# A change to a kernel

A Trainium2 kernel in raw Bass. Each change is traced through the code before it is run; then its result is given, and at the end why.

## The inputs

From the reference program:

~~~python
kernel_name = 'mk_conv_preact_d2_conv_nchw64_r2_4a0ae2'
~~~

The reference program's inputs, by name, type and shape:

~~~text
x: float32 [16, 32, 112, 112]
L1_conv_gn1_w: float32 [32]
L1_conv_gn1_b: float32 [32]
L1_conv_conv1_w: float32 [32, 33, 3, 3]
L1_conv_conv1_b: float32 [32]
L1_conv_gn2_w: float32 [32]
L1_conv_gn2_b: float32 [32]
L1_conv_conv2_w: float32 [32, 33, 3, 3]
L1_conv_conv2_b: float32 [32]
L1_conv_gn3_w: float32 [32]
L1_conv_gn3_b: float32 [32]
~~~

## The kernel

This version passes the check below. Parts that the changes do not touch are left out, as marked.

~~~python
from contextlib import ExitStack
import numpy as np
import concourse.bass as bass
from concourse import mybir
F32 = mybir.dt.float32
F16 = mybir.dt.float16
BF16 = mybir.dt.bfloat16
I32 = mybir.dt.int32
ALU = mybir.AluOpType
ACT = mybir.ActivationFunctionType
AX_X = mybir.AxisListType.X
RMAX = bass.bass_isa.ReduceOp.max
C = 32
H = 112
NA = H // 2
NB = NA + 1
P = NA + 1
HALF = NA // 2
AROWS = NA + 3
SLOTS = 2
STEPS = 6
DT = 1.0 / STEPS
EPS = 1e-5
R = 7
NP = 4
SEG = R * NA
BANK = 512
CQ = C // 2
NBATCH = CQ // 4
PIECE = CQ * H * H // 128
Z1, Z2, Y, IZ, IY, X0 = range(6)
MID, FOUR, FIVE, LAST_MID, LAST = range(5)
STATS = {
    MID: [(Z1, 0), (Z1, 1), (X0, 0), (Z2, 0), (Z2, 1)],
    FOUR: [(Z1, 0), (Z1, 1), (Z2, 0), (Z2, 1), (IZ, 0)],
    FIVE: [(Z1, 0), (IZ, 1), (Z1, 1), (IY, 0), (Z2, 0), (IY, 1), (Z2, 1)],
    LAST_MID: [(Z1, 0), (Z1, 1), (Z2, 0), (Z2, 1)],
    LAST: [(Z1, 0), (Z1, 1), (Z2, 0), (Z2, 1)],
}
POSTS = {
    MID: [(Z1, 0), (Z1, 1), (Z2, 0), (Y, 0), (Z2, 1), (Y, 1)],
    FOUR: [(Z1, 0), (Z1, 1), (Z2, 0), (Y, 0), (Z2, 1), (Y, 1), (IZ, 0)],
    FIVE: [(Z1, 0), (IZ, 1), (Z1, 1), (IY, 0), (Z2, 0), (IY, 1), (Z2, 1)],
    LAST_MID: [(Z1, 0), (Z1, 1), (Z2, 0), (Y, 0), (Z2, 1), (Y, 1)],
    LAST: [(Z1, 0), (Z1, 1), (Z2, 0), (Z2, 1)],
}
PRES = {MID: [(Z1, 0), (Z1, 1)],
        FOUR: [(Z1, 0), (Z1, 1), (IZ, 0)],
        FIVE: [(Z1, 0), (IZ, 1), (Z1, 1)],
        LAST_MID: [(Z1, 0), (Z1, 1)],
        LAST: [(Z1, 0), (Z1, 1)]}
NPOST = 4
NHALF_STEPS = 11
MEAN, E2, MS, ES, CYZ, VAR, VE, RSTD, SC, BI, T1, T2 = range(12)
NCOV = 4
HI_ACT, HI_DVE = 10, 6
G1, B1, G2, B2, G3, B3, CB1, CB2 = range(8)
LO_ROW = 32
# ... lines 59 to 64 stand in the diff
    k = np.arange(H)[:, None].astype(np.float64)
    m = np.arange(H)[None, :].astype(np.float64)
    d = np.cos(np.pi * (2.0 * m + 1.0) * k / (2.0 * H))
    scale = np.full((H, 1), np.sqrt(2.0 / H))
    scale[0, 0] = np.sqrt(1.0 / H)
    return (scale * d).astype(np.float32)
def constants():
    d = dct_matrix()
    dct = np.stack([d.T, d.T.reshape(H, NA, 2).transpose(0, 2, 1).reshape(H, H)], axis=1)
    p = np.arange(128)
    same = (p[:, None] % C == p[None, :] % C).astype(np.float32)
    mats = np.zeros((128, 3, 128), np.float32)
    mats[:, 0] = same / 4
    mats[:, 1] = same / (H * H)
    mats[:, 2] = 0.5 / H
    coef = np.zeros((128, 2, 4, 128), np.float32)
    for conv in range(2):
        for q in range(4):
            rx, ry = q // 2, q % 2
            top, left = ry == (1, 0)[conv], rx == 0
            for ky in range(3):
                for kx in range(3):
                    row = [0.0] * 8
                    if top and ky == 0:
                        row[0] = -1.0
                        row[1] = float(left and kx == 0)
                        row[2] = float(not left and kx == 2)
                    if not top and ky == 2:
                        row[3] = -1.0
                        row[4] = float(left and kx == 0)
                        row[5] = float(not left and kx == 2)
                    row[6] = -float(left and kx == 0)
                    row[7] = -float(not left and kx == 2)
                    coef[3 * ky + kx, conv, q, 0:8] = row
                    coef[3 * ky + kx, conv, q, LO_ROW:LO_ROW + 8] = row
    ind = np.zeros((128, RIM), np.float16)
    for base in (0, LO_ROW):
        for row, at in ((0, TOP), (3, BOTTOM)):
            ind[base + row, at:at + NA] = 1
            ind[base + row + 1, at] = 1
            ind[base + row + 2, at + NA - 1] = 1
        ind[base + 6:base + 8, COLUMN:] = 1
    return dct, mats, coef, ind
def build(nc, x, wt, w0, par, dct_c, mats_c, coef_c, ind_c, x1d, yd, out):
    B = x.shape[0]
    GROUPS = B // SLOTS
    NHALF = 2 * B
    HALVES = 2 * SLOTS
    with ExitStack() as ctx:
# ... lines 114 to 144 left out
        FIRST, SECOND = (xs[:], xn[:], x1s[:], bn0[:], m0[:]), (xsb, xnb, x1b, bn0b[:], m0b[:])
# ... lines 146 to 163 left out
        dps = pb("dps")
# ... lines 165 to 193 left out
        seam_copied = sem("seam_copied")
# ... lines 195 to 217 left out
        xn_done = sem("xn_done")
# ... lines 219 to 233 left out
        def events_before(table, first, g, s, kind):
            mid, four, five = (len(table[k]) for k in (MID, FOUR, FIVE))
# ... lines 236 to 240 left out
        def stats_before(g, s, kind):
            return events_before(STATS, HALVES + 2 * SLOTS, g, s, kind)
# ... lines 243 to 248 left out
        def tail_sum(engine, slot, k):
            def piece(t, at=0):
                return t[:, at:at + PIECE]
# ... lines 252 to 268 left out
        def grid_a_in_sbuf(t, q, n):
            at = (q ^ (2 * n)) * C
            return t[at:at + C, n * HALF * NA:(n + 1) * HALF * NA].rearrange("c (i j) -> c i j", j=NA)
# ... lines 272 to 281 left out
        def col(t, slot, kind, k, n=1):
# ... lines 283 to 285 left out
        def _(sp):
# ... lines 287 to 293 left out
            def load_half(index, n):
                sp.wait_ge(x1_done, NBATCH * n + 1)
                sp.dma_start(xs[:], x_half[bass.ds(index, 1)].rearrange("a h c w -> (a h) c w")).then_inc(xs_in, 16)
# ... lines 297 to 302 left out
            def store_half(n):
                sp.wait_ge(x1_done, NBATCH * (n + 1) + 1)
# ... lines 305 to 314 left out
            def last_piece(g, n):
                at = bass.ds((n + NHALF - HALVES) % NHALF, 1)
# ... lines 317 to 319 left out
                sp.dma_start(fin[:, 0, :], x1_piece[at].rearrange("a p n -> (a p) n")).then_inc(fin_in, 16)
                sp.dma_start(fin[:, 1, :], y_piece[at].rearrange("a p n -> (a p) n")).then_inc(fin_in, 16)
                sp.wait_ge(add_done, n + 2)
                sp.dma_start(out_piece[at].rearrange("a p n -> (a p) n"),
# ... lines 324 to 330 left out
            for image in range(SLOTS):
                for k in range(2):
                    sp.wait_ge(x1_done, NBATCH * (2 * image + k + 1) + 1)
# ... lines 334 to 393 left out
        def _(pool):
            def rsqrt(slot, kind, n):
                at = Y if kind == IY else kind
                pool.wait_ge(post_done, NPOST * n + 2)
                nc.gpsimd.tensor_tensor(col(small, slot, at, RSTD), col(small, slot, at, VE),
                                        half[:, 0:1], ALU.pow).then_inc(pow_done, 1)
            def wrap_rows(slot, c, wraps, pows):
                def row(q, i):
                    return hb[slot][q * C:(q + 1) * C, :, i * P + 1:i * P + 1 + NA]
                pool.wait_ge(pow_done, pows)
                pool.wait_ge(lo_done, NP * c + 1)
                pool.sem_inc(pool_gate, 1)
                nc.gpsimd.tensor_copy(row(0, NA), row(0, 0)).then_inc(wrap_copied, 1)
                pool.wait_ge(wrap_copied, 3 * wraps + 1)
                pool.sem_inc(pool_gate, 1)
                nc.gpsimd.tensor_copy(row(2, NA), row(2, 0)).then_inc(wrap_copied, 1)
                pool.wait_ge(wrap_copied, 3 * wraps + 2)
                pool.sem_inc(pool_gate, 1)
                nc.gpsimd.memset(row(0, 0), 0.0).then_inc(wrap_copied, 1)
                pool.wait_ge(wrap_copied, 3 * wraps + 3)
                pool.sem_inc(pool_gate, 1)
                nc.gpsimd.memset(row(2, 0), 0.0).then_inc(fix_done, 1)
                pool.wait_ge(fix_done, c + 1)
            def seam(slot, c, seams, pows):
                def row(p, idx):
                    return ha[slot][p * 64:(p + 1) * 64, :, idx * P + 1:idx * P + 1 + NA]
                pool.wait_ge(pow_done, pows)
                pool.wait_ge(lo_done, NP * c + 1)
                pool.sem_inc(pool_gate, 1)
                nc.gpsimd.tensor_copy(row(0, HALF + 1), row(1, HALF + 2)).then_inc(seam_copied, 1)
                pool.wait_ge(seam_copied, seams + 1)
                pool.sem_inc(pool_gate, 1)
                nc.gpsimd.tensor_copy(row(1, HALF + 1), row(0, HALF + 2)).then_inc(fix_done, 1)
                pool.wait_ge(fix_done, c + 1)
            def per_channel(v):
                return v.rearrange("p (c o) -> p c o", o=1).broadcast_to([H, CQ, H])
            def half_rsqrt(n, m):
                pool.wait_ge(s_m0, NHALF_STEPS * (n + 1))
                nc.gpsimd.tensor_tensor(m[:, 4, 0:CQ], m[:, 3, CQ:2 * CQ], half[0:H, :], ALU.pow).then_inc(pow0, 1)
            def normalise_half(n):
                pool.wait_ge(pow0, n + 1)
                nc.gpsimd.tensor_tensor(m0[:, 6, CQ:2 * CQ], m0[:, 6, 0:CQ], m0[:, 4, 0:CQ], ALU.mult
                                        ).then_inc(s_nb, 1)
                pool.wait_ge(s_nb, n - HALVES + 1)
                pool.sem_inc(pool_gate, 1)
                for c in range(CQ):
# ... lines 440 to 445 stand in the diff
                    pool.memset(hb[slot][:].bitcast(F32), 0.0).then_inc(pool_set, 1)
                pool.wait_ge(s_max, 1)
                for conv in range(2):
                    nc.gpsimd.partition_all_reduce(epsc[:, conv:conv + 1], small[:, 0, conv, 0:1], 128, RMAX
                                                   ).then_inc(pool_set, 1)
            pool.memset(half[:], -0.5).then_inc(pool_set, 1)
            pool.wait_ge(pool_set, 1)
            for image in range(SLOTS):
                half_rsqrt(2 * image, m0)
                nc.gpsimd.tensor_tensor(xn[:], xs[:], per_channel(m0[:, 2, 0:CQ]), ALU.subtract).then_inc(s_xn, 1)
                half_rsqrt(2 * image + 1, m0b)
                pool.wait_ge(s_xn, 2 * image + 1)
                nc.gpsimd.tensor_tensor(xn[:], xn[:], per_channel(m0[:, 4, 0:CQ]), ALU.mult).then_inc(s_xn, 1)
                if image == 0:
                    setup()
            pool.wait_ge(pool_set, 1 + 2 * SLOTS + 2)
            rsqrt(0, IZ, 0)
            rsqrt(0, IY, 1)
            seam(0, 0, 0, 2)
            rsqrt(1, IZ, 2)
            rsqrt(1, IY, 3)
            seam(1, 1, 1, 4)
            def step(g, s, kind):
                first = posts_before(g, s, kind)
                def rsqrt_of(what, slot):
                    n = first + POSTS[kind].index((what, slot))
                    rsqrt(slot, what, n)
                    return n + 1
                fixes = 2 * (STEPS * g + s)
                pows = rsqrt_of(Z1, 0)
                wrap_rows(0, conv_at(g, s, 1), fixes, pows)
                if kind == FIVE:
                    rsqrt_of(IZ, 1)
                pows = rsqrt_of(Z1, 1)
# ... lines 480 to 486 stand in the diff
                if kind == LAST:
# ... lines 488 to 493 stand in the diff
                    pows = rsqrt_of(Y, 1)
                seam(1, conv_at(g, s, 4), fixes + 3, pows)
                if kind == FOUR:
                    rsqrt_of(IZ, 0)
            with pool.Fori(0, GROUPS - 1) as g:
                with pool.Fori(0, HALVES) as s:
                    step(g, s, MID)
                step(g, 4, FOUR)
                step(g, 5, FIVE)
            with pool.Fori(0, STEPS - 1) as s:
                step(GROUPS - 1, s, LAST_MID)
            step(GROUPS - 1, 5, LAST)
            pool.wait_ge(x1_tail, 16 * HALVES)
            pool.wait_ge(y_tail[0], 32)
            for k in range(2):
                tail_sum(nc.gpsimd, 0, k)
        @block.scalar
        def _(act):
            def set_bias(conv, t, n):
                if isinstance(t, int):
                    bias, rim = cbias[:, conv, t:t + 1], rim_w[0:64, conv, t, :]
                else:
                    bias = cbias[:, conv, bass.ds(t, 1)]
                    rim = rim_w[0:64, conv, bass.ds(t, 1), :].rearrange("p a n -> p (a n)")
                nc.scalar.activation(bias_now[:, conv:conv + 1], bias, ACT.Identity).then_inc(bias_set, 1)
                nc.scalar.activation(rim_now[:, conv, :], rim, ACT.Identity).then_inc(bias_set, 1)
                act.wait_ge(bias_set, 2 * n + 2)
            def evacuate(slot, conv, phase, k, c):
                act.wait_ge(pair_done, NP * c + k + 1)
                at = 2 * BANK * PAIR_BANKS[phase][k]
                def move(dst, src, parts=slice(0, 128), **more):
                    return nc.scalar.activation(dst, src, ACT.Identity, bias=bias_now[parts, conv:conv + 1], **more)
                pair = cps[:, at:at + 2 * BANK].rearrange("p (n m) -> p n m", n=2)[:, :, 0:SEG]
                if conv == 1:
                    move(part(z[slot], k), pair, accum_out=zsum[:, slot, k, 0:1]).then_inc(evac_done, 1)
                    return
                if k == 0:
                    move(z[slot][:, 0:NA], cps[:, at:at + NA])
                    pair = cps[:, at + NA:at + 2 * BANK - NA].rearrange("p (n m) -> p n m", n=2)[:, :, 0:SEG]
                if k == NP - 1:
                    last = at + BANK + (R - 1) * NA
# ... lines 535 to 570 left out
            for n in range(HALVES):
                for b in range(NBATCH):
                    batch_copy(b, NBATCH * n + b, tps0)
# ... lines 574 to 588 left out
            def step(g, s, kind):
                yup = 2 * NP * (STEPS * g + s)
                sq = 2 * NP * (STEPS * g + s)
                hn = HALVES * (g + 1) + s
                sets = 1 + 2 * (STEPS * g + s)
                def posted(what, slot):
                    return NPOST * (posts_before(g, s, kind) + POSTS[kind].index((what, slot)) + 1)
                def final_state(slot, k):
                    act.wait_ge(yup_done, yup + NP * slot + 2 * k + 2)
                    act.wait_ge(post_done, posted(Z2, slot))
                    v = y[slot][:].rearrange("p (n m) -> p n m", n=2)[:, :, 2 * k * SEG:2 * (k + 1) * SEG]
                    nc.scalar.activation(v, v, ACT.Identity, bias=last_shift[:, slot:slot + 1]).then_inc(fin_done, 1)
                def state_part(slot, k, hi):
                    act.wait_ge(yup_done, yup + NP * slot + k + 1)
                    what = IY if kind == FIVE else Y
                    act.wait_ge(post_done, posted(what, slot))
                    activate(slot, what, k, hi)
                c = conv_at(g, s, 0)
                set_bias(1, s, sets)
                if kind == FIVE:
                    start_state(0, SLOTS * (g + 1), NPOST * (posts_before(g, 4, FOUR) + POSTS[FOUR].index((IZ, 0)) + 1))
# ... lines 610 to 625 left out
                activate(1, Z1, 0, False)
                squares(0, 0, c, sq + 0)
                activate(1, Z1, 1, False)
                evacuate(0, 1, 1, 1, c)
                activate(1, Z1, 2, False)
                squares(0, 1, c, sq + 1)
                evacuate(0, 1, 1, 2, c)
                activate(1, Z1, 3, False)
                evacuate(0, 1, 1, 3, c)
                squares(0, 2, c, sq + 2)
                squares(0, 3, c, sq + 3)
                if kind == FIVE:
                    start_squares(1, SLOTS * (g + 1) + 1, HALVES * (g + 1) + 1)
                c = conv_at(g, s, 2)
                if kind != LAST:
                    set_bias(0, s + 1 if kind != FIVE else 0, sets + 1)
                evacuate(1, 1, 2, 0, c)
                squares(1, 0, c, sq + 4)
                if kind != LAST:
                    state_part(0, 0, False)
                    state_part(0, 1, False)
                evacuate(1, 1, 2, 1, c)
                if kind != LAST:
                    state_part(0, 2, True)
                squares(1, 1, c, sq + 5)
                evacuate(1, 1, 2, 2, c)
                evacuate(1, 1, 2, 3, c)
                squares(1, 2, c, sq + 6)
                squares(1, 3, c, sq + 7)
                if kind != LAST:
                    state_part(0, 3, True)
                if kind in (FIVE, LAST):
                    final_state(0, 0)
                    final_state(0, 1)
                if kind == LAST:
                    final_state(1, 0)
                    final_state(1, 1)
                    return
                c = conv_at(g, s, 3)
                def copied(b):
                    if kind == MID:
# ... lines 667 to 682 stand in the diff
            with act.Fori(0, GROUPS - 1) as g:
                with act.Fori(0, HALVES) as s:
                    step(g, s, MID)
                step(g, 4, FOUR)
                step(g, 5, FIVE)
            with act.Fori(0, STEPS - 1) as s:
                step(GROUPS - 1, s, LAST_MID)
            step(GROUPS - 1, 5, LAST)
        @block.vector
        def _(dve):
            chain = [0]
            def link(ins):
                chain[0] += 1
                ins.then_inc(s_set, 1)
                dve.wait_ge(s_set, chain[0])
            def go(ins):
                chain[0] += 1
                ins.then_inc(s_set, 1)
            def settled():
                dve.wait_ge(s_set, chain[0])
            wsrc = z[0][:, 0:576].rearrange("p (v n) -> p v n", v=2)
            w0v = z[1][:, 0:256].rearrange("p (v n) -> p v n", v=2)
            wi = z[0][:, 1000:1576].rearrange("p (v n) -> p v n", v=2)
            sm = small[:, 1, :, :].rearrange("p a b -> p (a b)")
            scale = sm[:, 42:44]
            ab, neg, bound, fl, inv = sm[:, 0:8], sm[:, 8:16], sm[:, 16:18], sm[:, 18:20], sm[:, 20:22]
            mx, nmx = sm[:, 22:30], sm[:, 30:38]
            s_fl, s_inv = sm[:, 38:40], sm[:, 40:42]
            def setup_bounds():
                dve.wait_ge(setup_in, 16 * 7)
                go(nc.vector.tensor_scalar(gb[:, 4:5], prm[:, G3:G3 + 1], DT, None, ALU.mult))
                go(nc.vector.tensor_scalar(gb[:, 5:6], prm[:, B3:B3 + 1], DT, float(STEPS), ALU.mult, ALU.mult))
                link(nc.vector.tensor_scalar(neg, prm[:], -1.0, None, ALU.mult))
                link(nc.vector.tensor_tensor(ab, prm[:], neg, ALU.max))
                for conv, (gm, bt) in enumerate(((G1, B1), (G2, B2))):
                    go(nc.vector.tensor_scalar(bound[:, conv:conv + 1], ab[:, gm:gm + 1], float(H), ab[:, bt:bt + 1],
                                               ALU.mult, ALU.add))
                settled()
                power_of_two(bound, fl, inv)
                for conv, (gm, bt) in enumerate(((G1, B1), (G2, B2))):
                    for j in (0, 1):
# ... lines 724 to 729 left out
                for k, (src, op) in enumerate(((wi, ALU.max), (wi, ALU.min), (w0v, ALU.max), (w0v, ALU.min))):
# ... lines 731 to 736 left out
            def setup_weights():
# ... lines 738 to 746 left out
                for conv in range(2):
                    at = scale[:, conv:conv + 1]
                    go(nc.vector.tensor_scalar(gb[:, 6 + conv:7 + conv], at, at, EPS, ALU.mult, ALU.mult))
                    go(nc.vector.tensor_scalar(wi[:, conv, :], wi[:, conv, :], at, None, ALU.mult))
                    go(nc.vector.tensor_scalar(gs[:, conv, :], rim_ps[:, 128 * conv:128 * (conv + 1)], at, None, ALU.mult))
                    go(nc.vector.tensor_scalar(box[:, conv:conv + 1], box_ps[:, conv:conv + 1], at, None, ALU.mult))
                    go(nc.vector.tensor_scalar(cb[:, conv:conv + 1], prm[:, CB1 + conv:CB1 + conv + 1], at, None,
# ... lines 754 to 802 left out
            def post(slot, kind, ev, n, last=False, meanwhile=None):
                done = NPOST * n
                at = Y if kind == IY else kind
                eps = {Z1: gb[:, 6:7], Z2: gb[:, 7:8]}.get(kind, EPS)
                gamma = {Z1: gb[:, 2:3], Z2: gb[:, 4:5], IY: gb[:, 0:1], IZ: 1.0}[kind]
                beta = {Z1: gb[:, 3:4], Z2: shift[:, slot:slot + 1], IY: gb[:, 1:2], IZ: zero[:, 0:1]}[kind]
                bias = col(small, slot, kind, BI)
                if kind == Z2:
                    bias = last_shift[:, slot:slot + 1]
                dve.wait_ge(stat_done, ev + 1)
                if kind == Z2:
# ... lines 814 to 816 left out
                else:
                    nc.vector.tensor_copy(col(small, slot, at, MS, 2), sps[:, 0:2]).then_inc(stat_read, 1)
                dve.wait_ge(stat_read, ev + 2)
                nc.vector.scalar_tensor_tensor(out=col(small, slot, at, VAR), in0=col(small, slot, at, MS),
                                               scalar=col(small, slot, at, MS), in1=col(small, slot, at, ES),
                                               op0=ALU.mult, op1=ALU.subtract, reverse1=True).then_inc(post_done, 1)
                dve.wait_ge(post_done, done + 1)
                nc.vector.tensor_scalar(col(small, slot, at, VE), col(small, slot, at, VAR), 0.0, eps,
# ... lines 825 to 828 left out
                nc.vector.tensor_scalar(col(small, slot, kind, SC), col(small, slot, at, RSTD), gamma, None,
                                        ALU.mult).then_inc(post_done, 1)
                dve.wait_ge(post_done, done + 3)
                nc.vector.scalar_tensor_tensor(out=bias, in0=col(small, slot, at, MS),
                                               scalar=col(small, slot, kind, SC), in1=beta,
                                               op0=ALU.mult, op1=ALU.subtract, reverse1=True).then_inc(post_done, 1)
            def post_state(slot, ev, n, covs, meanwhile):
                done, mine = NPOST * n, NCOV * covs
                a, v = (lambda k, w=1: col(small, slot, Z2, k, w)), (lambda k: col(small, slot, Y, k))
# ... lines 838 to 883 left out
            def euler(slot, k):
                nc.vector.scalar_tensor_tensor(out=part(y[slot], k), in0=part(z[slot], k),
                                               scalar=col(small, slot, Z2, SC), in1=part(y[slot], k),
                                               op0=ALU.mult, op1=ALU.add).then_inc(yup_done, 1)
# ... lines 888 to 899 left out
            def pair_stats(slot, k, c, conv1s=0):
                dve.wait_ge(evac_done, NP * c + k + 1)
                for n in range(2):
                    at = NA + SEG * k + n * HALF * NA
                    m = SEG - NA * (k == NP - 1 and n == 1)
                    nc.vector.bn_stats(bn[slot][:, 2 * k + n, :], z[slot][:, at:at + m])
# ... lines 906 to 936 left out
            def half_post(n, ev, buffers=FIRST):
                m0 = buffers[4]
                b = NHALF_STEPS * n
                dve.wait_ge(stat_done, ev + 1)
                nc.vector.tensor_copy(m0[:, 2, :], sps[0:H, 0:2 * CQ]).then_inc(stat_read, 1)
                dve.wait_ge(stat_read, ev + 2)
                nc.vector.tensor_tensor(m0[:, 3, 0:CQ], m0[:, 2, 0:CQ], m0[:, 2, 0:CQ], ALU.mult).then_inc(s_m0, 1)
                nc.vector.tensor_scalar(m0[:, 6, 0:CQ], m0[:, 2, 0:CQ], -1.0, None, ALU.mult).then_inc(s_m0, 1)
                dve.wait_ge(s_m0, b + 9)
                nc.vector.tensor_tensor(m0[:, 4, CQ:2 * CQ], m0[:, 2, CQ:2 * CQ], m0[:, 3, 0:CQ], ALU.subtract
                                        ).then_inc(s_m0, 1)
                dve.wait_ge(s_m0, b + 10)
                nc.vector.tensor_scalar(m0[:, 3, CQ:2 * CQ], m0[:, 4, CQ:2 * CQ], 0.0, EPS, ALU.max, ALU.add
                                        ).then_inc(s_m0, 1)
# ... lines 951 to 962 left out
            for image in range(SLOTS):
                for k, (buffers, arrived) in enumerate(((FIRST, xs_in), (SECOND, xsb_in))):
# ... lines 965 to 967 left out
                    half_post(2 * image + k, 2 * image + k, buffers)
# ... lines 969 to 978 left out
                for k, (buffers, left) in enumerate(((FIRST, x1_out), (SECOND, x1b_out))):
                    if image > 0:
                        dve.wait_ge(left, 16 * image + (16, 0)[k])
                    for b in range(NBATCH):
                        if image == 1:
                            place_weights(k, b)
                            if NBATCH * k + b < 7:
                                start_stats(0, 0, (NBATCH * k + b,))
                        half_add(b, NBATCH * (2 * image + k) + b, xps0, buffers)
# ... lines 988 to 1005 left out
            def step(g, s, kind, adds=False):
                u = STEPS * g + s
                hn = HALVES * (g + 1) + s
                yz = 2 * NP * (5 * g + s)
                keeps = kind not in (FIVE, LAST)
                def pre_of(what, slot, groups):
                    pre(slot, what, groups, pres_before(g, s, kind) + PRES[kind].index((what, slot)))
                def post_of(what, slot, meanwhile=None):
                    post(slot, what, stats_before(g, s, kind) + STATS[kind].index((what, slot)),
                         posts_before(g, s, kind) + POSTS[kind].index((what, slot)), meanwhile=meanwhile)
                def stats_of(phase, k):
                    pair_stats((1, None, None, 0)[phase], k, conv_at(g, s, phase), 1 + 2 * u + (phase == 3))
# ... lines 1018 to 1020 left out
                def split_for(phase, k):
                    slot, conv = ((1, 0), (0, 1), (1, 1), (0, 0), (1, 0))[phase]
                    by_act = by_dve = None
                    if phase == 1:
                        by_act = HI_ACT * u + k
                    elif phase == 2:
                        by_dve = 2 * NP + HI_DVE * u + k
                    elif phase == 3 and k < 2:
                        by_dve = 2 * NP + HI_DVE * u + NP + k
                    elif phase == 3:
                        by_act = HI_ACT * u + NP + k - 2
                    else:
                        by_act = HI_ACT * u + NP + 2 + k
                    split(slot, conv, k, conv_at(g, s, phase), by_act, by_dve)
                def update(slot, meanwhile):
                    if keeps:
                        post_state(slot, stats_before(g, s, kind) + STATS[kind].index((Z2, slot)),
                                   posts_before(g, s, kind) + POSTS[kind].index((Z2, slot)),
                                   2 * (5 * g + s) + slot, meanwhile)
                        return
                    post_of(Z2, slot)
                    dve.wait_ge(post_done, NPOST * (posts_before(g, s, kind) + POSTS[kind].index((Z2, slot)) + 1))
                    if kind == FIVE:
                        nc.vector.tensor_copy(shift[:, slot:slot + 1], gb[:, 5:6]).then_inc(shift_set, 1)
                    meanwhile()
                dve.wait_ge(bn_done, 1 + 2 * u)
                pre_of(Z1, 0, 9)
                post_of(Z1, 0)
                if kind == FIVE:
                    dve.wait_ge(ibn_done, SLOTS * (g + 1) + 2)
                    pre_of(IZ, 1, 7)
                stats_of(0, 0)
                split_for(1, 0)
                if kind == MID:
                    dve.wait_ge(xs_in, 16 * first_place(hn) + 16)
                    half_stats(range(0, 4))
                split_for(1, 1)
                stats_of(0, 1)
                if kind == MID:
                    half_stats(range(4, 8))
                split_for(1, 2)
                if kind == FIVE:
                    post_of(IZ, 1)
                stats_of(0, 2)
                stats_of(0, 3)
                dve.wait_ge(bn_done, 2 + 2 * u)
                pre_of(Z1, 1, 9)
                split_for(1, 3)
                post_of(Z1, 1, meanwhile=(lambda: half_stats(range(8, 12))) if kind == MID else None)
                if kind == MID:
                    half_stats(range(12, CQ))
                    half_pre(hn)
                dve.wait_ge(y_new[0], 16 * (g + 1))
                dve.wait_ge(y_new[1], 16 * (g + 1))
                products_of(1, 0)
# ... lines 1076 to 1083 stand in the diff
                    start_stats(0, g + 1, (0, 1, 2))
                split_for(2, 2)
                if kind == FOUR:
                    start_stats(0, g + 1, (3, 4, 5, 6))
# ... lines 1088 to 1093 stand in the diff
                euler(0, 1)
                euler(0, 2)
                if kind == LAST:
                    euler(0, 3)
                    update(1, lambda: euler(1, 0))
                    for k in (1, 2, 3):
                        euler(1, k)
                    return
                split_for(3, 0)
                split_for(3, 1)
                products_of(2, 0)
                euler(0, 3)
                split_for(3, 2)
                products_of(2, 1)
                if kind == FIVE:
                    post_of(IY, 1)
                products_of(2, 2)
                products_of(2, 3)
                split_for(3, 3)
                def added(b):
                    if kind == MID:
# ... lines 1115 to 1141 stand in the diff
            with dve.Fori(0, GROUPS - 1) as g:
                with dve.Fori(0, HALVES) as s:
                    step(g, s, MID)
                step(g, 4, FOUR)
                step(g, 5, FIVE)
            with dve.Fori(0, HALVES) as s:
                step(GROUPS - 1, s, LAST_MID, adds=True)
            step(GROUPS - 1, 4, LAST_MID)
            step(GROUPS - 1, 5, LAST)
            dve.wait_ge(x1_tail, 16 * HALVES)
            dve.wait_ge(y_tail[1], 32)
            for k in range(2):
                tail_sum(nc.vector, 1, k)
        @block.tensor
        def _(pe):
            def rim_tables():
                pe.wait_ge(setup_in, 16 * 7)
                coef = z[1][:, 256:1280].rearrange("p (v q r) -> p v q r", v=2, q=4)
                w0v = z[1][:, 0:256].rearrange("p (v n) -> p v n", v=2)
                pe.wait_ge(s_set, 2)
                for conv in range(2):
                    for q in range(4):
                        pe.matmul(rim_ps[:, 128 * conv + q * C:128 * conv + (q + 1) * C], coef[:, conv, q, :],
                                  w0v[:, conv, q * C:(q + 1) * C], start=True, stop=True)
                    last = pe.matmul(box_ps[:, conv:conv + 1], w0v[:, conv, :], ones[:, 0:1], start=True, stop=True)
                last.then_inc(s_rimps, 1)
            def pair_tiles(conv, k):
                if conv == 0:
                    first = (0, R + 1) if k == 0 else (R * k + 1, R)
                    return (*first, R * k + 1 + HALF, R, 1)
                return (R * k, R, R * k + HALF, R, 0)
            def conv_phase(slot, conv, c, bank, what, k, between, ready):
                w = (w1, w2)[conv]
                h = (ha, hb)[conv][slot]
                p0, p_rows, q0, q_rows, q_idx = pair_tiles(conv, k)
                p_at, q_at = 2 * BANK * bank, 2 * BANK * bank + BANK
                swapped = conv == 1
                taps = {(0, 0): ((1, 0),), (1, 1): ((1, 0),), (1, 0): ((0, -1), (2, 0)), (0, 1): ((0, 0), (2, 1))}
                def piece(at, first, rows, idx, hin, hout, ix, ox, n):
                    kinds = [(wl, hl, tap, a) for wl, hl in ((0, 0), (0, 1), (1, 0)) for tap in taps[ix, ox]
                             for a in range(2)]
# ... lines 1183 to 1185 left out
                    dst = cps[hout * 64:(hout + 1) * 64, at:at + rows * NA].rearrange("p (i j) -> p i j", j=NA)
# ... lines 1187 to 1193 left out
                def rims(at, rows, hout, ox, top, bottom):
                    rim = rim_now[:, conv, 64 * ox:64 * ox + 64]
                    half_of = cps[hout * 64:(hout + 1) * 64]
                    edge = at + (NA - 1) * ox
                    if top:
                        pe.matmul(cps[hout * 64:(hout + 1) * 64, at:at + NA], rim, rim_i[0:64, TOP:TOP + NA],
                                  start=False, stop=False)
                    if bottom:
                        row = at + (rows - 1) * NA
# ... lines 1203 to 1207 left out
                for n in range(rounds):
                    if n in between:
                        between[n]()
# ... lines 1211 to 1231 left out
            def convolve(slot, conv, phase, c, sets, between=None, first=False):
                between = between or {}
                for i, (what, k) in enumerate(PHASES):
                    def ready():
# ... lines 1236 to 1249 left out
                        elif k == 2:
                            pe.wait_ge(x1_done, NBATCH * HALVES + 1)
                    conv_phase(slot, conv, c, PAIR_BANKS[phase][k], what, k,
                               {n: e for (j, n), e in between.items() if j == i}, ready)
                for (j, n), e in between.items():
# ... lines 1255 to 1268 left out
            def half_mean(n, ev, m0=m0):
                pe.wait_ge(stat_read, ev + 1)
                pe.wait_ge(s_m0, NHALF_STEPS * n + 7)
                pe.matmul(sps[0:H, 0:2 * CQ], mats[0:H, 2, 0:H], m0[:, 0, :], start=True, stop=True
                          ).then_inc(stat_done, 1)
# ... lines 1274 to 1278 left out
            def dct_columns(b, n, dst):
                pe.wait_ge(ts_done, n + 2)
                for c in range(4):
                    last = pe.matmul(dst[0:H, c * H:(c + 1) * H], ts[:, b % 2, c, :], dct[:, 1, :],
                                     start=True, stop=True)
                last.then_inc(xp_done, 1)
            rim_tables()
            for image in range(SLOTS):
                half_mean(2 * image, 2 * image)
                half_mean(2 * image + 1, 2 * image + 1, m0b)
                for k, (ready, src) in enumerate(((s_xn, xn), (s_xnb, xnb))):
                    n = NBATCH * (2 * image + k)
                    pe.wait_ge(ready, 2 * image + 2)
                    pe.wait_ge(ts_done, n + 1)
                    dct_rows(0, n, tps0, src)
                    for b in range(NBATCH):
                        if b < NBATCH - 1:
                            pe.wait_ge(ts_done, n + b + 2)
                            dct_rows(b + 1, n + b + 1, tps0, src)
                        pe.wait_ge(x1_done, n + b + 1)
                        dct_columns(b, n + b, xps0)
            statistics(0, IZ, HALVES, pre_done, 2)
            statistics(0, IY, HALVES + 1, isq_done, 2)
            pe.wait_ge(set_done, 1)
            convolve(0, 0, 3, 0, 1, {(6, 0): lambda: statistics(1, IZ, HALVES + 2, pre_done, 4)}, first=True)
            statistics(1, IY, HALVES + 3, isq_done, 3)
            def step(g, s, kind):
                sq = 2 * NP * (STEPS * g + s)
                yz = 2 * NP * (5 * g + s)
                hn = HALVES * (g + 1) + s
                sets = 1 + 2 * (STEPS * g + s)
                def statistics_of(what, slot):
                    if what in (Z1, IZ):
                        wait, value = pre_done, 2 * (pres_before(g, s, kind) + PRES[kind].index((what, slot)) + 1)
                    elif what == IY:
                        wait, value = isq_done, SLOTS * (g + 1) + slot + 2
                    else:
                        if kind not in (FIVE, LAST):
                            pe.wait_ge(yz_done, yz + NP * (slot + 1) + 2)
                        wait, value = sq_done, sq + NP * (slot + 1) + 2
                    statistics(slot, what, stats_before(g, s, kind) + STATS[kind].index((what, slot)), wait, value)
                def rows_of(b):
                    pe.wait_ge(x1_done, NBATCH * hn + b + 1)
                    if b == 0:
                        pe.wait_ge(xn_done, hn - HALVES + 1)
                    dct_rows(b, NBATCH * hn + b, dps)
                between = {(1, 8): lambda: statistics_of(Z1, 0)}
                if kind == FIVE:
                    between[5, 0] = lambda: statistics_of(IZ, 1)
# ... lines 1328 to 1349 stand in the diff
            with pe.Fori(0, GROUPS - 1) as g:
                with pe.Fori(0, HALVES) as s:
                    step(g, s, MID)
                step(g, 4, FOUR)
                step(g, 5, FIVE)
            with pe.Fori(0, STEPS - 1) as s:
                step(GROUPS - 1, s, LAST_MID)
            step(GROUPS - 1, 5, LAST)
def kernel(**inputs):
    import numpy as _np
    import concourse.bacc as _bacc
    from concourse import mybir as _mybir
    from concourse.bass_utils import run_bass_kernel_spmd as _run
    pre = "L1_conv_"
    x = _np.ascontiguousarray(inputs["x"])
    w = [_np.transpose(inputs[pre + f"conv{k}_w"], (1, 2, 3, 0)) for k in (1, 2)]
    wt = _np.concatenate([_np.tile(v[1:].reshape(C, 9 * C), (4, 1)) for v in w], axis=1)
    w0 = _np.zeros((128, 256), _np.float32)
    w0[0:9] = _np.concatenate([_np.tile(v[0].reshape(9, C), (1, 4)) for v in w], axis=1)
    par = _np.tile(_np.stack([inputs[pre + k] for k in (
        "gn1_w", "gn1_b", "gn2_w", "gn2_b", "gn3_w", "gn3_b", "conv1_b", "conv2_b")], axis=1), (4, 1))
    dct, mats, coef, ind = constants()
    arrays = {"x": x, "wt": wt, "w0": w0, "par": par, "dct": dct, "mats": mats,
              "coef": coef.reshape(128, 1024), "ind": ind}
    nc = _bacc.Bacc("TRN2", target_bir_lowering=False, num_devices=1)
    feed, aps = {}, []
    for name, a in arrays.items():
        a = _np.ascontiguousarray(a)
        feed[f"in_{name}_dram"] = a
        aps.append(nc.dram_tensor(f"in_{name}_dram", a.shape, _mybir.dt.from_np(a.dtype), kind="ExternalInput").ap())
    B = x.shape[0]
    x1d = nc.dram_tensor("x1_dram", (B, C, H, 2, NA), _mybir.dt.float32, kind="Internal").ap()
    yd = nc.dram_tensor("y_dram", (B, C, H, 2, NA), _mybir.dt.float32, kind="Internal").ap()
    out = nc.dram_tensor("out_0_dram", x.shape, _mybir.dt.float32, kind="ExternalOutput").ap()
    build(nc, *aps, x1d, yd, out)
    r = _run(nc, [feed], core_ids=[0])
    return r.results[0]["out_0_dram"]
~~~

## The check

Each version is built for the chip and then run in the instruction-level simulator with its race detector on. The run must end, and the outputs must be finite and agree with the reference within bounds. A version can fail by a data race, a semaphore race, a deadlock, NaN or inf, wrong values, a read of memory that it has not written, or a refusal by the build. The simulator fills memory that was never written with NaN and refuses most reads of bytes that still belong to an earlier tile.

## Change 1, to the kernel above

~~~diff
--- before.py
+++ after.py
@@ -59,6 +59,7 @@
 PHASES = (("X", 0), ("X", 1), ("Y", 0), ("X", 2), ("Y", 1), ("X", 3), ("Y", 2), ("Y", 3))
 PAIR_BANKS = ((0, 1, 2, 0), (1, 2, 0, 1), (2, 0, 1, 2), (2, 0, 1, 2))
 PAIR_LAG = ((3, 3, 3, 3), (3, 3, 3, 3), (3, 3, 3, 3), (1, 4, 4, 3))
+DCT_ROUNDS = (((1, 0), (1, 9)), ((3, 2), (3, 10)), ((5, 0), (5, 8)), ((6, 4), (8, 0)))
 TOP, BOTTOM, COLUMN = 0, NA, 2 * NA
 RIM = 2 * NA + R + 1
 def dct_matrix():
@@ -440,6 +441,7 @@
                     last = nc.gpsimd.tensor_scalar(xn[:, c, :], xs[:, c, :], m0[:, 4, c:c + 1],
                                                    m0[:, 6, CQ + c:CQ + c + 1], ALU.mult, ALU.add)
                 last.then_inc(xn_done, 1)
+                pool.wait_ge(xn_done, n - HALVES + 1)
             def setup():
                 for slot in range(SLOTS):
                     pool.memset(ha[slot][:].bitcast(F32), 0.0).then_inc(pool_set, 1)
@@ -480,7 +482,6 @@
                 wrap_rows(1, conv_at(g, s, 2), fixes + 1, pows)
                 if kind == MID:
                     half_rsqrt(HALVES * (g + 1) + s, m0)
-                    normalise_half(HALVES * (g + 1) + s)
                 if kind == FIVE:
                     rsqrt_of(IY, 0)
                 rsqrt_of(Z2, 0)
@@ -488,6 +489,8 @@
                     rsqrt_of(Z2, 1)
                     return
                 pows = rsqrt_of(*((IY, 1) if kind == FIVE else (Y, 0)))
+                if kind == MID:
+                    normalise_half(HALVES * (g + 1) + s)
                 seam(0, conv_at(g, s, 3), fixes + 2, pows)
                 pows = rsqrt_of(Z2, 1)
                 if kind != FIVE:
@@ -667,16 +670,16 @@
                         batch_copy(b, NBATCH * hn + b, dps)
                 copied(0)
                 evacuate(0, 0, 3, 0, c)
+                copied(1)
                 state_part(1, 0, True)
-                copied(1)
                 state_part(1, 1, True)
                 evacuate(0, 0, 3, 1, c)
                 copied(2)
                 state_part(1, 2, True)
+                state_part(1, 3, True)
+                copied(3)
                 evacuate(0, 0, 3, 2, c)
-                copied(3)
                 evacuate(0, 0, 3, 3, c)
-                state_part(1, 3, True)
                 if kind == FIVE:
                     final_state(1, 0)
                     final_state(1, 1)
@@ -1076,8 +1079,6 @@
                 split_for(2, 0)
                 split_for(2, 1)
                 products_of(1, 1)
-                if kind == MID:
-                    half_post(hn, stats_before(g, s, kind) + STATS[MID].index((X0, 0)))
                 if kind == FIVE:
                     post_of(IY, 0)
                 if kind == FOUR:
@@ -1088,6 +1089,8 @@
                     dve.wait_ge(ibn_done, SLOTS * (g + 1) + 1)
                     pre_of(IZ, 0, 7)
                 products_of(1, 2)
+                if kind == MID:
+                    half_post(hn, stats_before(g, s, kind) + STATS[MID].index((X0, 0)))
                 split_for(2, 3)
                 products_of(1, 3)
                 update(0, lambda: euler(0, 0))
@@ -1115,27 +1118,28 @@
                         if b == 0:
                             dve.wait_ge(x1_out, 16 * first_place(hn) + 16)
                         half_add(b, NBATCH * hn + b, dps)
-                update(1, lambda: euler(1, 0))
+                update(1, (lambda: added(0)) if kind == MID else lambda: euler(1, 0))
+                if kind == MID:
+                    euler(1, 0)
+                stats_of(3, 0)
                 euler(1, 1)
+                split_for(4, 0)
+                added(1)
                 euler(1, 2)
-                added(0)
-                stats_of(3, 0)
-                split_for(4, 0)
-                euler(1, 3)
-                added(1)
                 split_for(4, 1)
                 stats_of(3, 1)
-                added(2)
+                euler(1, 3)
                 split_for(4, 2)
                 if kind == MID:
                     with dve.If(g > 0):
                         last_add(g * HALVES + s)
                 if adds:
                     last_add(g * HALVES + s)
+                added(2)
+                split_for(4, 3)
                 stats_of(3, 2)
+                stats_of(3, 3)
                 added(3)
-                stats_of(3, 3)
-                split_for(4, 3)
                 if kind == FOUR:
                     post_of(IZ, 0)
                     start_stats(1, g + 1, range(7))
@@ -1328,22 +1332,22 @@
                 convolve(1, 0, 0, conv_at(g, s, 0), sets, between)
                 between = {(1, 8): lambda: statistics_of(Z1, 1)}
                 if kind == MID:
-                    between[3, 0] = lambda: half_mean(hn, stats_before(g, s, kind) + STATS[MID].index((X0, 0)))
+                    between[6, 0] = lambda: half_mean(hn, stats_before(g, s, kind) + STATS[MID].index((X0, 0)))
                 if kind == FIVE:
                     between[5, 0] = lambda: statistics_of(IY, 0)
                 convolve(0, 1, 1, conv_at(g, s, 1), sets + 1, between)
-                between = {(1, 3): lambda: statistics_of(Z2, 0)}
+                between = {(1, 8): lambda: statistics_of(Z2, 0)}
                 if kind == FIVE:
                     between[6, 0] = lambda: statistics_of(IY, 1)
                 convolve(1, 1, 2, conv_at(g, s, 2), sets + 1, between)
                 if kind == LAST:
                     statistics_of(Z2, 1)
                     return
-                between = {(1, 3): lambda: statistics_of(Z2, 1)}
+                between = {(1, 5): lambda: statistics_of(Z2, 1)}
                 if kind == MID:
-                    for b in range(NBATCH):
-                        between[1 + 2 * b, 0] = lambda b=b: rows_of(b)
-                        between[2 + 2 * b, 0] = lambda b=b: dct_columns(b, NBATCH * hn + b, dps)
+                    for b, at in enumerate(DCT_ROUNDS):
+                        between[at[0]] = lambda b=b: rows_of(b)
+                        between[at[1]] = lambda b=b: dct_columns(b, NBATCH * hn + b, dps)
                 if kind == FOUR:
                     between[8, 0] = lambda: statistics_of(IZ, 0)
                 convolve(0, 0, 3, conv_at(g, s, 3), sets + 2, between)
~~~

### Trace

1. Hunks in diff order.
 - `DCT_ROUNDS`: PE positions for four DCT batches.
 - Pool: `pool.wait_ge(xn_done, n - HALVES + 1)` after the normalise; `normalise_half` moves from before `rsqrt_of(IY/Z2)` to after `rsqrt_of(Y, 0)`, before `seam(0)` (`xs`, `xn`, `m0`, `s_nb`, `xn_done`, `pool_gate`).
 - ACT: `copied(1)` precedes `state_part(1, 0)`; `state_part(1, 3)` and `copied(3)` precede `evacuate(0, 0, 3, 2, c)`.
 - DVE: `half_post` moves after `products_of(1, 2)`; `added(0)` becomes the `meanwhile` of `update(1)` in MID; eulers, stats, splits and adds reorder.
 - PE: `half_mean` from (3, 0) to (6, 0); Z2,0 from (1, 3) to (1, 8); Z2,1 from (1, 3) to (1, 5); rows and columns at `DCT_ROUNDS`.

2. X0 statistic. Does the `sps` event order still match `STATS[MID]` = Z1,0; Z1,1; X0; Z2,0; Z2,1? PE gives Z1,0 in phase 0, Z1,1 at (1, 8) of phase 1, X0 at (6, 0), Z2,0 in phase 2 and Z2,1 in phase 3. DVE reads in the order `post_of(Z1, 1)`, `half_post`, `update(0)`, `update(1)`. The events match. `half_mean` waits `stat_read, ev + 1`, so it cannot overwrite an unread Z1,1 result.

3. Can `half_post` and `half_mean` block each other? Before `half_post`, DVE runs `products_of(1, 2)`, whose inputs are evacuated after pair 2. Pair 2 ends with ("Y", 2), index 6, and `half_mean` is issued at round 0 of that index. It waits `s_m0 >= 11n + 7`, supplied by `half_pre(hn)` earlier on DVE. `split_for(2, 3)` comes after `half_post` but feeds phase 2 only. No cycle.

4. Pool order. `half_rsqrt` waits `s_m0 >= 11(n + 1)`, the end of `half_post`; then come Z2,0 and Y,0. On DVE, `half_post` precedes `update(0)`, so Pool reaches Z2,0 in time. `normalise_half` then needs only `pow0`, `s_nb` and `xn_done`, all Pool's own. At n = 4 its waits are `pow0 >= 5`, `s_nb >= 1`, `xn_done >= 1`; `pow0` had four increments in setup. At n = 7 they are 8, 4, 4. The following `seam(0)` needs `pow_done` already counted and `lo_done >= NP * c + 1` from `split_for(3, 0)`. `POSTS[MID]` order is untouched.

5. `xn`, `xs`, `m0` lifetimes. `rows_of(0)` waits `xn_done >= hn - HALVES + 1`, so PE reads finished data. The next normalise is behind `half_rsqrt`, behind `half_post`, behind a `half_mean` on PE after all rows of the old half; the Trainium skill's TensorE page says matmuls complete in program order. `load_half` waits `x1_done >= NBATCH * n + 1`, all prior adds, and those follow rows that waited for `xn_done`. The next `half_post` writes `m0[:, 6, 0:CQ]` only after `added(3)` of this half, which depends on Pool's read. Closed by those waits.

6. PE sequence in phase 3, MID: rows0 (1,0), Z2,1 (1,5), cols0 (1,9), rows1 (3,2), cols1 (3,10), rows2 (5,0), cols2 (5,8), rows3 (6,4), cols3 (8,0). Keys are distinct. Does round 10 exist? `kinds` has 3 × taps × 2 entries, 6 or 12; the unchanged (1, 8) must fire on an X piece, so X exceeds 8 rounds. The count is in left-out lines, but 12 covers 9 and 10, and 4 on a Y piece is below even 6.

7. `dps` reuse. rows(b) waits `x1_done >= 4hn + b + 1`, meaning add b-1 finished; `dct_columns` waits `ts_done >= n + 2`, the copy of b. Rows, copy, columns, add remain serial for each b, with the same parity of `ts[:, b % 2]`. No overlap in the bank is created.

8. Does `added(0)` inside `update(1)` deadlock? It needs cols0. That needs `copied(0)`, which ACT issues after squares(1, 3) and `state_part(0, 3)`, both satisfied by work before `update(1)` (`euler(0, 3)` precedes it). rows0 needs the Pool normalise, behind `update(0)` only. Z2,1 at (1, 5) needs phase-2 squares and `products_of(2, 3)`, already issued. Between rounds 5 and 9 nothing depends on the unfinished post. The position of `meanwhile` inside `post_state` is left out; on either side the PE and ACT chain needs none of its results.

9. Cross-engine walk after that.
 - DVE `euler(1, 0)`, then `stats_of(3, 0)` needs evacuate 0: pair 0 ends at index 2, before rows1.
 - `euler(1, 1)`, then `split_for(4, 0)` needs `state_part(1, 0)`, behind `copied(1)`, behind rows1 (3,2), behind `added(0)`: already done.
 - `added(1)` needs cols1 (3,10): available after `copied(1)`.
 - `euler(1, 2)`, then `split_for(4, 1)` needs `state_part(1, 1)`, which needs `yup + 6`: euler(1, 1) is done.
 - `stats_of(3, 1)` needs evacuate 1: pair 1 ends at index 4. `euler(1, 3)` follows.
 - `split_for(4, 2)` needs `state_part(1, 2)`, behind `copied(2)`, behind rows2 (5,0), behind `added(1)`. X3 reuses bank pair 2 of pair 0, evacuated before `copied(1)`.
 - `added(2)` needs cols2 (5,8). `split_for(4, 3)` needs `state_part(1, 3)`: euler(1, 3) is done.
 - `stats_of(3, 2)` needs evacuate 2, behind `copied(3)`, behind rows3 (6,4), behind `added(2)`: done.
 - `stats_of(3, 3)` follows pair 3; `added(3)` needs cols3 (8,0), behind `copied(3)`. Acyclic.

10. Are scratch buffers in `activate` a hazard, with `state_part(1, 2)` and (1, 3) back to back? If a part waits for the preceding split, (1, 3) needs `split_for(4, 2)`, and that precedes `added(2)`, the first event needing ACT's `copied(3)`. Even a single buffer gives no cycle. `by_act` order stays 4, 2, 4 increments per step, total 10.

11. `z[1]` and `y[1]`: eulers are later, so can next-step evacuation overwrite `z[1]` before `euler(1, 3)` reads it? ACT has waited `yup + NP + 4` in `state_part(1, 3)` before the next step, covering all four eulers. `z[0]` is covered by `state_part(0, 3)` likewise. In FIVE, `final_state(1, *)` stays after all `state_part(1, *)`.

12. `last_add` now precedes `added(2)`. The printed SP waits on `x1_done` are at `NBATCH * n + 1`, whole halves, and `last_add` was and is between `added(1)` and `added(3)`; SP sees the same threshold order. In LAST_MID `added` does nothing. FIVE keeps Z2,0 (1, 8) before IY,1 (6, 0).

13. Step 9 holds the riskiest new dependency: `split_for(4, 0)` on `state_part(1, 0)` behind `copied(1)`. It closes because `added(0)` is already inside `update(1)`. The unprinted round count and `post_state` body leave a small doubt, deadlock first. The forecast is a pass.

Verdict before the run: it passes the check (chance of passing: 86 in 100).

### Result

The version passed the check. It also gave the right result on a Trainium2 chip.

## Why change 1 passed

A near version failed with a data race:

~~~text
RaceCondition: Serialization hazard (Pool instruction with Q7 core 4 reading SBUF partitions 64-79 then Pool instruction with Q7 core 0 reading SBUF partitions 64-79): the earlier instruction is Pool instruction #60 and engine Pool is only synchronized with Pool instructions through #44 when the current instruction issues; two Q7 cores both reading, or both writing, the same 16 SBUF partitions at the same time can corrupt data and hang the Pool engine (seen on trn2 hardware). Make the Pool engine wait for the earlier instruction's completion before it issues the current one.
Earlier instruction:
[cut]
~~~

From that version to this one:

~~~diff
--- before.py
+++ after.py
@@ -442,4 +442,5 @@
                                                    m0[:, 6, CQ + c:CQ + c + 1], ALU.mult, ALU.add)
                 last.then_inc(xn_done, 1)
+                pool.wait_ge(xn_done, n - HALVES + 1)
             def setup():
                 for slot in range(SLOTS):
~~~

The change puts `normalise_half` directly before `seam(0)`. Its 16 `tensor_scalar` calls (CQ = 32 // 2) run from partition 0, so core 4 reads partitions 64-79. The seam's first copy reads `row(1, HALF + 2)`, which starts at partition 64, so there core 0 reads 64-79. Cores count from the operand's start partition.

In the earlier kernel `rsqrt_of(Z2, 0)` and `rsqrt_of(Y, 0)` followed the normalise, and `seam` waited for the later pow with `pool.wait_ge(pow_done, pows)`. After the move both pows precede the normalise, so that wait covers none of the 16 calls.

The near version lacks only `pool.wait_ge(xn_done, n - HALVES + 1)`. Its message has Pool synchronized through #44 while #60 is the earlier instruction. The distance is 16: likely #44 is the `tensor_tensor` awaited through `s_nb` and #60 the last `tensor_scalar`, which carries `then_inc(xn_done, 1)`. The new wait is for that increment.

The deciding rule is in the message: two Q7 cores must not read the same 16 partitions at once. The Trainium skill's GPSIMD page supports half of it: consecutive Pool instructions are no barrier between cores. This version passed in the simulator and on the chip.

The trace in hindsight. No step says what the line that decides the case is for. Step 1 lists the `xn_done` wait and step 4 only counts its values. Step 4 notes that the seam follows the normalise with "`pow_done` already counted", but does not ask what still holds the seam back from the `tensor_scalar` calls. Step 13 names a dependency between engines, `split_for(4, 0)` on `state_part(1, 0)`, as riskiest.

Step 10 is false: "`added(2)`, the first event needing ACT's `copied(3)`". `added(2)` needs the columns after `copied(2)`; `stats_of(3, 2)`, which needs evacuate 2, is the first on DVE to need `copied(3)`. The absence of a cycle survives.

Steps 6, 8 and 10 lean on left-out lines: round counts, the body of `post_state`, the buffers of `activate`. The run settles that these orders finish.

To carry over. When a Pool instruction moves next to another, find the semaphore wait that lay between them through intervening Pool work.
